# A change to a kernel

A Trainium2 kernel in raw Bass. Each change is traced through the code before it is run; then its result is given, and at the end why.

## The inputs

From the reference program:

~~~python
kernel_name = 'mk_dlrm_tower_d1_rec_r8_3e0854'
~~~

The reference program's inputs, by name, type and shape:

~~~text
dense_ctx: float32 [2048, 16]
ids: int32 [2048, 27]
tbl_0: float32 [1250, 128]
tbl_1: float32 [12500, 128]
tbl_2: float32 [125000, 128]
tbl_3: float32 [1250, 128]
tbl_4: float32 [1000, 128]
tbl_5: float32 [1250, 128]
tbl_6: float32 [12500, 128]
tbl_7: float32 [12500, 128]
tbl_8: float32 [12500, 128]
tbl_9: float32 [1250, 128]
tbl_10: float32 [1250, 128]
tbl_11: float32 [1250, 128]
tbl_12: float32 [1000, 128]
tbl_13: float32 [12500, 128]
tbl_14: float32 [12500, 128]
tbl_15: float32 [1250, 128]
tbl_16: float32 [1000, 128]
tbl_17: float32 [1250, 128]
tbl_18: float32 [12500, 128]
tbl_19: float32 [1000, 128]
tbl_20: float32 [12500, 128]
tbl_21: float32 [1250, 128]
tbl_22: float32 [1000, 128]
tbl_23: float32 [1250, 128]
tbl_24: float32 [1250, 128]
tbl_25: float32 [1000, 128]
tbl_26: float32 [1250, 128]
W_top1: float32 [367, 512]
b_top1: float32 [512]
W_top2: float32 [512, 256]
b_top2: float32 [256]
W_top3: float32 [256, 1]
~~~

## The kernel

This version passes the check below. Lines that stand in the diff are not repeated here, as marked.

~~~python
from contextlib import ExitStack
import concourse.bass as bass
from concourse import mybir
ALU = mybir.AluOpType
ACT = mybir.ActivationFunctionType
F32 = mybir.dt.float32
F32R = mybir.dt.float32r
F16 = mybir.dt.float16
I32 = mybir.dt.int32
P = 128
DMA = 16
# ... lines 12 to 25 stand in the diff
        for j in range(i + 1, F):
            pair[i, j] = len(pair)
    order = [pair[min(i, (i + s) % F), max(i, (i + s) % F)]
             for s in range(F // 2, 0, -1) for i in range(F - 1, -1, -1)]
    return order + list(range(len(pair), rows))
def dlrm_tower(nc, dense_ctx, ids, tables, W1, b1, W2, b2, W3, out):
    batch, F = ids.shape
    D = tables[0].shape[1]
    ND = dense_ctx.shape[1]
    H1, H2 = W1.shape[1], W2.shape[1]
    TILES = batch // P
    UT = 2
    UNITS = TILES // UT
    UB = UT * P
    GROUP = 4
    QP = P // GROUP
    PAIRS = F * (F - 1) // 2
    K1 = -(-(PAIRS + ND) // P)
    C1, C2 = H1 // P, H2 // P
    assert D == P and F <= QP and PAIRS + ND == W1.shape[0] and TILES % UT == 0
    TG = [[f0 + step * n for n in range(count)] for f0, step, count in GATHERED]
    NT = len(TG)
    TH = NT // 2
    assert NT % 2 == 0 and sorted(sum(TG, []) + list(ONEHOT)) == list(range(F))
    slot_of = {f: n for n, f in enumerate(sum(TG, []))}
    NF = len(slot_of)
    NO = len(ONEHOT)
    VR = SPLIT_ROWS
    chunks = [tables[f].shape[0] // VR for f in ONEHOT]
    first_chunk = [sum(chunks[:n]) for n in range(NO)]
    CMAX = max(chunks)
    kinds = sorted(set(chunks))
    RP = NO // 2
    CH = CMAX // 2
    assert all(tables[f].shape[0] % (2 * VR) == 0 and tables[f].shape[0] < 2048 for f in ONEHOT)
# ... lines 61 to 67 stand in the diff
    DRAM_ROWS = F * (S + 2 * F)
    Z_START = F * F - S * F - (F - 1)
    z_parts = [(c, min(P, PAIRS - c * P)) for c in range(K1)]
    dense_row = PAIRS - (K1 - 1) * P
    assert 0 < dense_row and dense_row + ND <= P
# ... lines 73 to 85 stand in the diff
        def bank(name):
            return ctx.enter_context(nc.psum_tensor(name, [P, 4, P], F32))
        def sem(name):
# ... lines 89 to 95 stand in the diff
        W1_sb = [sb(f"W1_sb{n}", [P, K1, H1], F32R) for n in range(2)]
        W2_sb = [sb(f"W2_sb{n}", [P, C1, H2], F32R) for n in range(2)]
        W3_sb = [sb(f"W3_sb{n}", [P, C2], F32R) for n in range(2)]
        W3_raw = sb("W3_raw", [P, C2])
# ... lines 100 to 111 stand in the diff
        Gs_all = sb("Gs_all", [P, F, P])
        Gs = [Gs_all[P // UT * u:P // UT * u + F, :, :] for u in range(UT)]
# ... lines 114 to 119 stand in the diff
        W2_raw = whole[:, 0:C1 * H2].rearrange("p (c n) -> p c n", c=C1)
        Z = whole[:, 0:K1 * UB].rearrange("p (c b) -> p c b", c=K1)
        hidden = whole[:, K1 * UB:(K1 + 2) * UB].rearrange("p (n b) -> p n b", n=2)
        Zs = [sb(f"Zs{n}", [P, K1, UB], F32R) for n in range(2)]
        h1 = [sb(f"h1_{n}", [P, C1, UB], F32R) for n in range(2)]
# ... lines 125 to 132 stand in the diff
            return flat(b)[:, n * UB:(n + 1) * UB]
        ids_landed = sem("ids_landed")
        dense_landed = sem("dense_landed")
        bias_landed = sem("bias_landed")
        cleared = sem("cleared")
# ... lines 138 to 144 stand in the diff
        W_landed = [sem(f"W{n}_landed") for n in (1, 2, 3)]
        W_high = sem("W_high")
        W_low = sem("W_low")
        idx_ready = sem("idx_ready")
        gathered = [sem(f"gathered{q}") for q in range(NT)]
        slot_free = sem("slot_free")
        rows_t_done = sem("rows_t_done")
        rows_t_dve = sem("rows_t_dve")
        rows_t_act = sem("rows_t_act")
# ... lines 154 to 167 stand in the diff
        z_low = sem("z_low")
        m_done = sem("m_done")
        relu_done = sem("relu_done")
        relu_low = sem("relu_low")
        y_ready = sem("y_ready")
        out_landed = sem("out_landed")
        block = ctx.enter_context(nc.Block())
        def wait_since(eng, semaphore, count):
# ... lines 176 to 182 stand in the diff
        def quarter(n):
            table = n // 4 * 2 + n % 2
            count = chunks[table] // 2
            return table, n // 2 % 2 * count, count
        def weight_rows(c):
            return min(P, W1.shape[0] - c * P)
        @block.sync
        def _(sp):
            sp.dma_start(ids_sb[:], ids.rearrange("(p t) f -> p t f", t=TILES)).then_inc(ids_landed, DMA)
            def load_quarter(n):
                table, c0, count = quarter(n)
                if n >= RAW:
                    sp.wait_ge(low_ready, n - RAW + 1)
                sp.dma_start(raw[n % RAW][:, 0:count, :],
                             tables[ONEHOT[table]].rearrange("(p c) d -> p c d", p=VR)[:, c0:c0 + count, :])\
                  .then_inc(raw_landed[n % RAW], DMA)
            load_quarter(0)
            sp.dma_start(rows[:, :, QP:], dense_ctx.rearrange("(p t) f -> p t f", t=TILES)).then_inc(dense_landed, DMA)
            for n in range(1, RAW):
                load_quarter(n)
            with nc.allow_non_contiguous_dma("vectors, once"):
# ... lines 204 to 209 stand in the diff
            sp.wait_ge(rows_t_act, RG)
# ... lines 211 to 223 stand in the diff
                    dst = bass.AP(tensor=scratch.tensor, offset=scratch.offset + start * P,
                                  ap=[[(F - 1) * P, i1 - i0], [F * P, j1 - j0], [1, P]])
                    sp.dma_start(dst, Gs[u][i0:i1, F - j1:F - j0, :]).then_inc(rows_landed[u], DMA)
                if not first:
                    sp.wait_ge(z_low, i)
                sp.dma_start(Z[dense_row:dense_row + ND, K1 - 1, u * P:(u + 1) * P], denseT[:, bass.ts(t, 1), :])\
                  .then_inc(z_landed[u], DMA)
                sp.wait_ge(rows_landed[u], DMA * len(BLOCKS) * (i + 1))
                for c, n in z_parts:
                    start = Z_START + c * P
                    sp.dma_start(Z[0:n, c, u * P:(u + 1) * P], spread_rows[u][start:start + n, :])\
# ... lines 235 to 243 stand in the diff
        @block.gpsimd
        def _(pool):
            def gather_tile(i, u, first):
                t = UT * i + u
                pool.wait_ge(idx_ready, t + 1)
                pool.sem_inc(slot_free, 1)
                for q, group in enumerate(TG):
                    if not first:
                        pool.wait_ge(t_done, NT * (t - 1) + q + 1)
                        pool.sem_inc(slot_free, 1)
                    for f in group:
                        pool.indirect_dma_start(
                            E[:, slot_of[f], :], None, tables[f],
                            bass.IndirectOffsetOnAxis(ap=idx[:, u, f:f + 1], axis=0),
                        ).then_inc(gathered[q], DMA)
            pool.memset(ident[:], 0.0).then_inc(cleared, 1)
            pool.wait_ge(cleared, 1)
            pool.affine_select(out=ident[:], in_=ident[:], compare_op=ALU.not_equal, fill=1.0, base=0,
                               pattern=[[-1, P]], channel_multiplier=1).then_inc(ident_ready, 1)
            for n, c in enumerate(kinds):
                pool.iota(number[n][:], pattern=[[1, c]], base=0, channel_multiplier=c).then_inc(numbers_made, 1)
            gather_tile(0, 0, True)
            gather_tile(0, 1, False)
            with pool.Fori(1, UNITS) as i:
                for u in range(UT):
                    gather_tile(i, u, False)
        @block.tensor
        def _(pe):
            pe.wait_ge(ident_ready, 1)
            pe.wait_ge(rows_ready, 1)
            pe.wait_ge(dense_landed, DMA)
            for g in range(RG):
                for n in range(4):
                    last = pe.transpose(row_banks[g][0:QP + ND, n, :], rows[:, 4 * g + n, :], ident[:])
                last.then_inc(rows_t_done, 1)
            def T(i, u, q, first):
                t = UT * i + u
                pe.wait_ge(gathered[q], DMA * len(TG[q]) * (t + 1))
                if q >= 2 or not first:
                    pe.wait_ge(et_act if q % 2 else et_dve, TH * t + q // 2)
                else:
                    pe.wait_ge(rows_t_dve, RG)
                    pe.wait_ge(rows_t_act, RG)
# ... lines 287 to 298 stand in the diff
                pe.wait_ge(onehot_ready, n + 1)
                if first:
                    pe.wait_ge(low_ready, 2 * h + 2)
# ... lines 302 to 312 stand in the diff
                    for c in range(count):
                        chunk = first_chunk[table] + count * (h % 2) + c
                        for part in (high, low):
                            last = pe.matmul(half(banks[k], 0), part[:, chunk, :], onehot[h % 2][:, k, c, :],
# ... lines 317 to 324 stand in the diff
                    pe.wait_ge(et_dve, TH * t + TH)
# ... lines 326 to 333 stand in the diff
                    moving = ET[:, u, b:b + GROUP, 0:F]
                    last = pe.matmul(flat(psG[s % 2])[:, m * GROUP * F:(m + 1) * GROUP * F],
                                     stationary, moving, start=True, stop=True)
                last.then_inc(g_done, 1)
            def min_units(n):
                return min(n, UNITS) if isinstance(n, int) else n
            def products(out_, weights, values, begins, ends):
                for w, v in ((0, 0), (0, 1), (1, 0)):
# ... lines 342 to 387 stand in the diff
            unit(1)
            with pe.Fori(2, UNITS - 1) as i:
                unit(i)
            unit(UNITS - 1, last_unit=True)
            for s in range(NS):
# ... lines 393 to 399 stand in the diff
            [(W2_raw, W2_sb, lambda w: w[:, :, :])],
            [(W3_raw, W3_sb, lambda w: w[:, :])],
        ]
        def copy_et(eng, copy, i, u, q, first, done):
            t = UT * i + u
            f0, step, count = GATHERED[q]
            eng.wait_ge(t_done, NT * t + q + 1)
            if not first:
# ... lines 408 to 446 stand in the diff
                dve.wait_ge(high_ready, n + 1)
                dve.tensor_tensor(low[:, c0:c0 + count, :], raw[n % RAW][:, 0:count, :],
                                  high[:, c0:c0 + count, :].bitcast(F32), ALU.subtract).then_inc(low_ready, 1)
# ... lines 450 to 463 stand in the diff
                for raw_w, parts, shape in weight_parts[n]:
                    dve.wait_ge(W_high, n + 1)
                    last = dve.tensor_tensor(shape(parts[1]), shape(raw_w), shape(parts[0]).bitcast(F32), ALU.subtract)
                last.then_inc(W_low, 1)
            def split_z_low(i):
                dve.wait_ge(z_high, i + 1)
                for cs, n in z_pieces:
                    last = dve.tensor_tensor(Zs[1][0:n, cs, :], Z[0:n, cs, :], Zs[0][0:n, cs, :].bitcast(F32),
                                             ALU.subtract)
                last.then_inc(z_low, 1)
            def hidden_low(i, m):
                h, n = (h1, m) if m < C1 else (h2, m - C1)
                dve.wait_ge(relu_done, RELUS * i + m + 1)
                dve.tensor_tensor(h[1][:, n, :], hidden[:, m % 2, :], h[0][:, n, :].bitcast(F32), ALU.subtract)\
                   .then_inc(relu_low, 1)
            dve.wait_ge(numbers_made, len(kinds) + 1)
            for h in range(2):
                split_low(2 * h)
# ... lines 482 to 514 stand in the diff
                            write_y(i - 1)
                if first:
                    split_weights_low(1)
                    split_weights_low(2)
            def next_indices(i, u, last_unit):
                if not last_unit:
                    dve.wait_ge(t_done, NT * (UT * i + u) + NT)
                    dve.tensor_copy(idx[:, u:u + 1, :], ids_sb[:, bass.ts(UT * (i + 1) + u, 1), :])\
                       .then_inc(idx_ready, 1)
            def write_y(i):
                dve.wait_ge(m_done, MS * i + MS)
                dve.tensor_copy(y_sb[:, :, bass.ds(UT * i, UT)].rearrange("o p t -> o t p"),
                                half(psO[0], 0)[0:1, :].rearrange("o (t p) -> o t p", t=UT)).then_inc(y_ready, 1)
            unit(0, first=True)
            unit(1)
# ... lines 530 to 542 stand in the diff
            def split_high(n):
                table, c0, count = quarter(n)
                c0 += first_chunk[table]
                act.wait_ge(raw_landed[n % RAW], DMA * (n // RAW + 1))
                act.copy(high[:, c0:c0 + count, :], raw[n % RAW][:, 0:count, :]).then_inc(high_ready, 1)
            def copy_o(i, r, first):
                act.wait_ge(o_done, 2 * RP * i + 2 * r + 2)
                if not first:
                    act.wait_ge(g_done, NS * UT * i)
                for k in range(2):
# ... lines 553 to 571 stand in the diff
                    last = act.copy(shape(parts[0]), shape(raw_w))
                last.then_inc(W_high, 1)
            def split_z_high(i):
                for u in range(UT):
                    act.wait_ge(z_landed[u], ZD * i + ZD)
                wait_since(act, m_done, MS * (i - 1) + C1)
                for cs, n in z_pieces:
                    last = act.copy(Zs[0][0:n, cs, :], Z[0:n, cs, :])
                last.then_inc(z_high, 1)
            split_high(0)
            split_high(1)
# ... lines 583 to 594 stand in the diff
                        if first and n + 2 < 2 * RP:
                            split_high(2 * n + 4)
# ... lines 597 to 617 stand in the diff
            split_weights_high(2)
            act.wait_ge(bias_landed, 2 * DMA)
            unit(1)
            with act.Fori(2, UNITS - 1) as i:
# ... lines 622 to 633 stand in the diff
    from concourse.bass_utils import run_bass_kernel_spmd
    nc = bacc.Bacc("TRN2", target_bir_lowering=False, num_devices=1)
    arrays, aps = {}, {}
    for name, value in inputs.items():
        if name == "W_top1":
            value = np.asarray(value)[weight_order(inputs["ids"].shape[1], value.shape[0])]
        arrays[f"in_{name}"] = np.ascontiguousarray(value)
        a = arrays[f"in_{name}"]
        aps[name] = nc.dram_tensor(f"in_{name}", a.shape, mybir.dt.from_np(a.dtype), kind="ExternalInput").ap()
    batch, features = inputs["ids"].shape
    out = nc.dram_tensor("y_out", (batch, 1), F32, kind="ExternalOutput").ap()
    dlrm_tower(nc, aps["dense_ctx"], aps["ids"], [aps[f"tbl_{f}"] for f in range(features)],
               aps["W_top1"], aps["b_top1"], aps["W_top2"], aps["b_top2"], aps["W_top3"], out)
    result = run_bass_kernel_spmd(nc, [arrays], core_ids=[0])
    return result.results[0]["y_out"]
~~~

## The check

Each version is built for the chip and then run in the instruction-level simulator with its race detector on. The run must end, and the outputs must be finite and agree with the reference within bounds. A version can fail by a data race, a semaphore race, a deadlock, NaN or inf, wrong values, a read of memory that it has not written, or a refusal by the build. The simulator fills memory that was never written with NaN and refuses most reads of bytes that still belong to an earlier tile.

## Change 1, to the kernel above

~~~diff
--- before.py
+++ after.py
@@ -12,14 +12,6 @@
 SPLIT_ROWS = 125
 ONEHOT = (4, 12, 16, 19, 22, 25, 24, 26)
 GATHERED = ((0, 1, 4), (5, 1, 4), (9, 1, 3), (13, 1, 3), (17, 3, 3), (18, 3, 2))
-def spread(few, many):
-    steps, taken = [], 0
-    for n, step in enumerate(few):
-        steps.append(step)
-        upto = len(many) * (n + 1) // len(few)
-        steps += many[taken:upto]
-        taken = upto
-    return steps
 def weight_order(F, rows):
     pair = {}
     for i in range(F):
@@ -61,7 +53,6 @@
     assert NO % 4 == 0 and all(chunks[2 * r] == chunks[2 * r + 1] for r in range(RP))
     SG = 4
     NS = P // GROUP // SG
-    VQ, AQ = (0,), (1, 2, 3)
     S = F // 2
     assert F % 2 and S * F == PAIRS
     BLOCKS = ((0, S + 1, 1, F, 0), (S + 1, F, S + 2, F, 0), (S + 1, F, 0, S, 1))
@@ -73,13 +64,17 @@
     ZD = DMA * (K1 + 1)
     MS = C1 + C2 + 1
     RELUS = C1 + C2
-    g_steps = [("G", s) for s in range(NS)]
-    o_steps = [("O", h) for h in range(2 * RP)]
-    t_steps = [("T", q) for q in range(NT)]
-    PHASE_A = spread(t_steps, g_steps + o_steps[:RP + 1] + [("Z", 0)] + o_steps[RP + 1:])
-    PHASE_B = [(step[0], int(step[1])) for step in
-               "T0 M0 M1 G0 G1 T1 M2 G2 M3 T2 G3 G4 T3 M4 G5 M5 G6 T4 G7 M6 T5".split()]
-    assert sorted(PHASE_B) == sorted(g_steps + t_steps + [("M", m) for m in range(MS)])
+    def steps(line):
+        return [(step[0], int(step[1])) for step in line.split()]
+    PHASE_A = steps("T0 O0 G0 G1 G2 T1 G3 G4 O1 G5 T2 G6 G7 O2 T3 O3 O4 T4 O5 O6 T5 Z0 O7")
+    PHASE_B = steps("T0 M0 M1 G0 G1 T1 M2 G2 M3 T2 G3 H0 G4 T3 M4 G5 M5 G6 T4 G7 M6 T5 H1")
+    FIRST_A = steps("O0 O1 T0 T1 O2 T2 O3 T3 O4 T4 O5 T5 O6 O7")
+    FIRST_B = steps("T0 G0 G1 T1 G2 H0 G3 T2 G4 H1 G5 T3 G6 T4 G7 T5")
+    every = sorted([("O", h) for h in range(2 * RP)] + [("T", q) for q in range(NT)] * 2 +
+                   [("G", s) for s in range(NS)] + [("H", 0), ("H", 1)])
+    assert sorted(FIRST_A + FIRST_B) == every
+    assert sorted(PHASE_A + PHASE_B) == sorted(every + [("G", s) for s in range(NS)] +
+                                               [("M", m) for m in range(MS)] + [("Z", 0)])
     with ExitStack() as ctx:
         def sb(name, shape, dt=F32):
             return ctx.enter_context(nc.sbuf_tensor(name, shape, dt))
@@ -89,7 +84,7 @@
             return ctx.enter_context(nc.semaphore(name))
         ids_sb = sb("ids_sb", [P, TILES, F], I32)
         idx = sb("idx", [P, UT, F], I32)
-        idsT = sb("idsT", [F, TILES, P], F16)
+        idsT = sb("idsT", [NO, TILES, P], F16)
         wide = sb("wide", [P, TILES * P])
         denseT = wide[0:ND, :].rearrange("d (t p) -> d t p", t=TILES)
         y_sb = wide[QP:QP + 1, :].rearrange("o (p t) -> o p t", t=TILES)
@@ -100,12 +95,11 @@
         b1_sb = sb("b1_sb", [P, C1])
         b2_sb = sb("b2_sb", [P, C2])
         ident = sb("ident", [P, P])
-        select = sb("select", [F, NO, VR], F16)
         number = [sb(f"number{c}", [VR, c], I32) for c in kinds]
         numberf = [sb(f"numberf{c}", [VR, c]) for c in kinds]
         high = sb("high", [VR, sum(chunks), D], F32R)
         low = sb("low", [VR, sum(chunks), D], F32R)
-        index = sb("index", [VR, 2, 2, UB])
+        index = sb("index", [VR, NO, UB], F16)
         onehot = [sb(f"onehot{n}", [VR, 2, CH, UB], F32R) for n in range(2)]
         E = sb("E", [P, NF, D])
         ET = sb("ET", [P, UT, P, QP])
@@ -114,6 +108,7 @@
         RAW = F // CH
         raw = [Gs_all[0:VR, n * CH:(n + 1) * CH, :] for n in range(RAW)]
         spread_rows = [nc.dram_tensor(f"spread_rows{u}", [DRAM_ROWS, P], F32, kind="Internal").ap() for u in range(UT)]
+        ids_rows = nc.dram_tensor("ids_rows", [UNITS, NO * UB], F16, kind="Internal").ap()
         whole = sb("whole", [P, K1 * H1])
         rows = whole[:, 0:TILES * (QP + ND)].rearrange("p (t c) -> p t c", t=TILES)
         W1_raw = whole[:, :].rearrange("p (c n) -> p c n", c=K1)
@@ -125,8 +120,8 @@
         h2 = [sb(f"h2_{n}", [P, C2, UB], F32R) for n in range(2)]
         psT = [bank(f"psT{n}") for n in range(2)]
         psG = [bank(f"psG{n}") for n in range(2)]
-        psR = [bank(f"psR{n}") for n in range(2)]
         psO = [bank(f"psO{n}") for n in range(2)]
+        psM = [bank(f"psM{n}") for n in range(2)]
         def flat(b):
             return b[:, :, :].rearrange("p a b -> p (a b)")
         def half(b, n):
@@ -138,7 +133,6 @@
         ident_ready = sem("ident_ready")
         numbers_made = sem("numbers_made")
         rows_ready = sem("rows_ready")
-        select_ready = sem("select_ready")
         raw_landed = [sem(f"raw_landed{n}") for n in range(RAW)]
         high_ready = sem("high_ready")
         low_ready = sem("low_ready")
@@ -154,14 +148,13 @@
         t_done = sem("t_done")
         et_dve = sem("et_dve")
         et_act = sem("et_act")
-        r_done = sem("r_done")
-        index_ready = sem("index_ready")
+        ids_written = sem("ids_written")
+        index_landed = sem("index_landed")
         onehot_ready = sem("onehot_ready")
         o_done = sem("o_done")
         o_copied = sem("o_copied")
         g_done = sem("g_done")
-        gs_dve = sem("gs_dve")
-        gs_act = sem("gs_act")
+        gs_copied = sem("gs_copied")
         rows_landed = [sem(f"rows_landed{u}") for u in range(UT)]
         z_landed = [sem(f"z_landed{u}") for u in range(UT)]
         z_high = sem("z_high")
@@ -176,7 +169,7 @@
             if not (isinstance(count, int) and count <= 0):
                 eng.wait_ge(semaphore, count)
         row_banks = [psT[0], psT[1], psG[0], psG[1]]
-        o_banks = [psO, psG]
+        o_banks = [psO, psM]
         RG = TILES // 4
         assert RG == len(row_banks)
         QUARTERS = 2 * NO
@@ -204,6 +197,20 @@
                 sp.dma_start(W3_raw[:], W3.rearrange("(c p) n -> p (c n)", p=P)).then_inc(W_landed[2], DMA)
                 sp.dma_start(b1_sb[:], b1.rearrange("(c p) -> p c", p=P)).then_inc(bias_landed, DMA)
                 sp.dma_start(b2_sb[:], b2.rearrange("(c p) -> p c", p=P)).then_inc(bias_landed, DMA)
+            def write_ids(g0, g1):
+                sp.wait_ge(rows_t_dve, g1)
+                t0, t1 = 4 * g0, 4 * g1
+                sp.dma_start(ids_rows[t0 // UT:t1 // UT, :].rearrange("i (k b) -> k i b", k=NO),
+                             idsT[:, t0:t1, :].rearrange("k (i u) p -> k i (u p)", u=UT)).then_inc(ids_written, DMA)
+            def load_index(i, first=False):
+                if not first:
+                    sp.wait_ge(onehot_ready, 2 * RP * i)
+                sp.dma_start(index[:].rearrange("v k b -> v (k b)"),
+                             ids_rows[bass.ds(i, 1), :].to_broadcast([VR, NO * UB])).then_inc(index_landed, DMA)
+            write_ids(0, 1)
+            sp.wait_ge(ids_written, DMA)
+            load_index(0, True)
+            write_ids(1, RG)
             for n in range(RAW, QUARTERS):
                 load_quarter(n)
             sp.wait_ge(rows_t_dve, RG)
@@ -211,13 +218,14 @@
             for c in range(K1):
                 n = weight_rows(c)
                 sp.dma_start(W1_raw[0:n, c, :], W1[c * P:c * P + n, :]).then_inc(W_landed[0], DMA)
+            sp.wait_ge(ids_written, 2 * DMA)
+            load_index(1)
             sp.wait_ge(W_low, 1)
             sp.dma_start(W2_raw, W2.rearrange("(c p) n -> p c n", p=P)).then_inc(W_landed[1], DMA)
             sp.wait_ge(W_low, 2)
             def scatter_tile(i, u, first):
                 t = UT * i + u
-                sp.wait_ge(gs_dve, NS * t + NS)
-                sp.wait_ge(gs_act, NS * t + NS)
+                sp.wait_ge(gs_copied, NS * t + NS)
                 for i0, i1, j0, j1, wrap in BLOCKS:
                     scratch = spread_rows[u]
                     start = F * F - (j1 - 1 - i0 + wrap * F) * F - i0
@@ -235,9 +243,12 @@
                       .then_inc(z_landed[u], DMA)
             for u in range(UT):
                 scatter_tile(0, u, True)
-            with sp.Fori(1, UNITS) as i:
+            with sp.Fori(1, UNITS - 1) as i:
+                load_index(i + 1)
                 for u in range(UT):
                     scatter_tile(i, u, False)
+            for u in range(UT):
+                scatter_tile(UNITS - 1, u, False)
             sp.wait_ge(y_ready, UNITS)
             sp.dma_start(out.rearrange("b o -> o b"), y_sb.rearrange("o p t -> o (p t)")).then_inc(out_landed, DMA)
             sp.wait_ge(out_landed, DMA)
@@ -287,12 +298,7 @@
                 for n, f in enumerate(TG[q]):
                     last = pe.transpose(psT[q % 2][:, n, :], E[:, slot_of[f], :], ident[:])
                 last.then_inc(t_done, 1)
-            def R(i, r):
-                for n in range(2):
-                    last = pe.matmul(half(psR[r % 2], n)[0:VR, :], select[:, 2 * r + n, :], idsT[:, bass.ts(i, UT), :],
-                                     start=True, stop=True)
-                last.then_inc(r_done, 1)
-            def O(i, h, first, last_unit):
+            def O(i, h, first):
                 n = 2 * RP * i + h
                 r = h // 2
                 banks = o_banks[r % 2]
@@ -302,11 +308,9 @@
                 if h % 2 == 0:
                     wait_since(pe, o_copied, RP * i + r - 1)
                     if r == 0:
+                        wait_since(pe, y_ready, i - 1)
+                    if r == 1:
                         wait_since(pe, relu_done, RELUS * (i - 1))
-                        wait_since(pe, y_ready, i - 1)
-                    if r == 1 and not first:
-                        pe.wait_ge(gs_dve, NS * UT * i)
-                        pe.wait_ge(gs_act, NS * UT * i)
                 count = chunks[2 * r] // 2
                 for k in range(2):
                     table = 2 * r + k
@@ -317,8 +321,6 @@
                                              start=(h % 2 == 0 and c == 0 and part is high),
                                              stop=(h % 2 == 1 and c == count - 1 and part is low))
                 last.then_inc(o_done, 1)
-                if h % 2 and (r + 2 < RP or not last_unit):
-                    R(i + (r + 2) // RP, (r + 2) % RP)
             def G(i, u, s, first):
                 t = UT * i + u
                 if s == 0:
@@ -326,8 +328,7 @@
                     pe.wait_ge(et_act, TH * t + TH)
                     pe.wait_ge(o_copied, RP * i + RP)
                 if not (first and s < 2):
-                    pe.wait_ge(gs_dve, NS * t + s - 1)
-                    pe.wait_ge(gs_act, NS * t + s - 1)
+                    pe.wait_ge(gs_copied, NS * t + s - 1)
                 for m in range(SG):
                     b = GROUP * (s * SG + m)
                     stationary = ET[:, u, b:b + GROUP, :].rearrange("d b f -> d (b f)")
@@ -342,46 +343,45 @@
                     last = pe.matmul(out_, weights(w), values(v), start=(begins and (w, v) == (0, 0)),
                                      stop=(ends and (w, v) == (1, 0)))
                 return last
-            def M(i, m):
+            def M(i, m, tail=False):
                 if m == 0:
                     pe.wait_ge(z_low, i + 1)
-                    pe.wait_ge(o_copied, RP * min_units(i + 2) - 1)
-                elif m >= 2:
+                    pe.wait_ge(o_copied, RP * min_units(i + 2))
+                if m >= 2 or tail:
                     pe.wait_ge(relu_done, RELUS * i + m - 1)
-                if m in (C1, C1 + C2):
-                    pe.wait_ge(relu_low, RELUS * i + m)
                 if m < C1:
                     for c in range(K1):
                         n = weight_rows(c)
-                        last = products(half(psO[m % 2], 0), lambda w: W1_sb[w][0:n, c, m * P:(m + 1) * P],
+                        last = products(half(psM[m % 2], 0), lambda w: W1_sb[w][0:n, c, m * P:(m + 1) * P],
                                         lambda v: Zs[v][0:n, c, :], c == 0, c == K1 - 1)
                 elif m < C1 + C2:
                     for c in range(C1):
-                        last = products(half(psO[m % 2], 0), lambda w: W2_sb[w][:, c, (m - C1) * P:(m - C1 + 1) * P],
+                        if m == C1:
+                            pe.wait_ge(relu_low, RELUS * i + c + 1)
+                        last = products(half(psM[m % 2], 0), lambda w: W2_sb[w][:, c, (m - C1) * P:(m - C1 + 1) * P],
                                         lambda v: h1[v][:, c, :], c == 0, c == C1 - 1)
                 else:
+                    if tail:
+                        pe.wait_ge(y_ready, i)
                     for c in range(C2):
+                        pe.wait_ge(relu_low, RELUS * i + C1 + c + 1)
                         last = products(half(psO[0], 0)[0:1, :], lambda w: W3_sb[w][:, c:c + 1],
                                         lambda v: h2[v][:, c, :], c == 0, c == C2 - 1)
                 last.then_inc(m_done, 1)
-            pe.wait_ge(rows_t_dve, RG)
-            pe.wait_ge(select_ready, 1)
-            R(0, 0)
-            R(0, 1)
             def unit(i, first=False, last_unit=False):
-                for step, n in PHASE_A:
+                for step, n in FIRST_A if first else PHASE_A:
                     if step == "T":
                         T(i, 0, n, first)
                     elif step == "O":
-                        O(i, n, first, last_unit)
-                    elif step == "G" and not first:
+                        O(i, n, first)
+                    elif step == "G":
                         G(i - 1, 1, n, False)
-                for step, n in PHASE_B:
+                for step, n in FIRST_B if first else PHASE_B:
                     if step == "T":
                         T(i, 1, n, False)
                     elif step == "G":
                         G(i, 0, n, first)
-                    elif not (first or last_unit):
+                    elif step == "M" and not last_unit:
                         M(i - 1, n)
             unit(0, first=True)
             pe.wait_ge(W_low, 3)
@@ -393,7 +393,7 @@
                 G(UNITS - 1, 1, s, False)
             for i in (UNITS - 2, UNITS - 1):
                 for m in range(MS):
-                    M(i, m)
+                    M(i, m, i == UNITS - 1)
         z_pieces = [(slice(0, K1 - 1), P), (slice(K1 - 1, K1), weight_rows(K1 - 1))]
         weight_parts = [
             [(W1_raw, W1_sb, lambda w, cs=cs, n=n: w[0:n, cs, :]) for cs, n in z_pieces],
@@ -408,39 +408,37 @@
                 eng.wait_ge(g_done, NS * (t - UT) + NS)
             dst = ET[:, u, :, f0:f0 + step * (count - 1) + 1:step].rearrange("d p f -> d f p")
             copy(dst, psT[q % 2][:, 0:count, :]).then_inc(done, 1)
-        def copy_gs(eng, copy, i, u, s, quarters, done):
+        def copy_gs(act, i, u, s):
             t = UT * i + u
             if s == 0:
-                wait_since(eng, rows_landed[u], DMA * len(BLOCKS) * i)
-            eng.wait_ge(g_done, NS * t + s + 1)
-            for g in quarters:
+                wait_since(act, rows_landed[u], DMA * len(BLOCKS) * i)
+            act.wait_ge(g_done, NS * t + s + 1)
+            for g in range(GROUP):
                 block = flat(psG[s % 2])[QP * g:QP * g + F, g * F:]
                 src = bass.AP(tensor=block.tensor, offset=block.offset + F - 1,
                               ap=[list(block.ap[0]), [GROUP * F, SG], [-1, F]])
                 dst = Gs[u][:, :, s * SG * GROUP:(s + 1) * SG * GROUP]\
                     .rearrange("i j (n c) -> i n j c", c=GROUP)[:, :, :, g]
-                last = copy(dst, src)
-            last.then_inc(done, 1)
+                last = act.copy(dst, src)
+            last.then_inc(gs_copied, 1)
         @block.vector
         def _(dve):
-            dve.memset(rows[:, :, F:QP], 0.0)
+            dve.memset(rows[:, :, NO:QP], 0.0)
             dve.wait_ge(ids_landed, DMA)
             for u in range(UT):
                 dve.tensor_copy(idx[:, u, :], ids_sb[:, u, :]).then_inc(idx_ready, 1)
-            dve.tensor_copy(rows[:, :, 0:F], ids_sb[:]).then_inc(rows_ready, 1)
+            for r in range(RP):
+                f0, f1 = ONEHOT[2 * r:2 * r + 2]
+                last = dve.tensor_copy(rows[:, :, 2 * r:2 * r + 2], ids_sb[:, :, f0:f1 + 1:f1 - f0])
+            last.then_inc(rows_ready, 1)
             dve.memset(ET[:, :, :, F:], 0.0)
-            dve.wait_ge(ident_ready, 1)
-            for k, f in enumerate(ONEHOT):
-                last = dve.tensor_copy(select[:, k, :], ident[0:F, f:f + 1].to_broadcast([F, VR]))
-            last.then_inc(select_ready, 1)
             dve.wait_ge(numbers_made, len(kinds))
             for n in range(len(kinds)):
                 last = dve.tensor_copy(numberf[n][:], number[n][:])
             last.then_inc(numbers_made, 1)
             for g in range(RG):
                 dve.wait_ge(rows_t_done, g + 1)
-                dve.tensor_scalar(idsT[:, 4 * g:4 * g + 4, :], row_banks[g][0:F, :, :], 2047.0, None, ALU.min)\
-                   .then_inc(rows_t_dve, 1)
+                dve.tensor_copy(idsT[:, 4 * g:4 * g + 4, :], row_banks[g][0:NO, :, :]).then_inc(rows_t_dve, 1)
             def split_low(n):
                 table, c0, count = quarter(n)
                 c0 += first_chunk[table]
@@ -450,14 +448,14 @@
             def H(i, h, first=False):
                 n = 2 * RP * i + h
                 r = h // 2
-                dve.wait_ge(index_ready, RP * i + r + 1)
+                dve.wait_ge(index_landed, DMA * i + DMA)
                 if not first:
                     dve.wait_ge(o_done, n - 1)
                 count = chunks[2 * r] // 2
                 numbers = numberf[kinds.index(chunks[2 * r])]
                 for c in range(count):
                     v = count * (h % 2) + c
-                    last = dve.tensor_scalar(onehot[h % 2][:, :, c, :], index[:, r % 2, :, :],
+                    last = dve.tensor_scalar(onehot[h % 2][:, :, c, :], index[:, 2 * r:2 * r + 2, :],
                                              numbers[:, v:v + 1], None, ALU.is_equal)
                 last.then_inc(onehot_ready, 1)
             def split_weights_low(n):
@@ -482,33 +480,28 @@
                 split_low(2 * h + 1)
                 H(0, h, True)
             def unit(i, first=False, last_unit=False):
-                for step, n in PHASE_A:
+                for step, n in FIRST_A if first else PHASE_A:
                     if step == "T" and n % 2 == 0:
                         copy_et(dve, dve.tensor_copy, i, 0, n, first, et_dve)
                     elif step == "T" and n == NT - 1:
                         next_indices(i, 0, last_unit)
-                    elif step == "O":
-                        if first and n + 2 < 2 * RP:
+                    elif step == "O" and n + 2 < 2 * RP:
+                        if first:
                             split_low(2 * n + 4)
                             split_low(2 * n + 5)
-                        if n + 2 < 2 * RP:
-                            H(i, n + 2)
-                        elif not last_unit:
-                            H(i + 1, n + 2 - 2 * RP)
-                    elif step == "Z" and not first:
+                        H(i, n + 2)
+                    elif step == "Z":
                         split_z_low(i - 1)
-                    elif step == "G" and not first:
-                        copy_gs(dve, dve.tensor_copy, i - 1, 1, n, VQ, gs_dve)
                 if first:
                     split_weights_low(0)
-                for step, n in PHASE_B:
+                for step, n in FIRST_B if first else PHASE_B:
                     if step == "T" and n % 2 == 0:
                         copy_et(dve, dve.tensor_copy, i, 1, n, first, et_dve)
                     elif step == "T" and n == NT - 1:
                         next_indices(i, 1, last_unit)
-                    elif step == "G":
-                        copy_gs(dve, dve.tensor_copy, i, 0, n, VQ, gs_dve)
-                    elif step == "M" and not (first or last_unit):
+                    elif step == "H" and not last_unit:
+                        H(i + 1, n)
+                    elif step == "M" and not last_unit:
                         if n < RELUS:
                             hidden_low(i - 1, n)
                         else:
@@ -530,13 +523,11 @@
             with dve.Fori(2, UNITS - 1) as i:
                 unit(i)
             unit(UNITS - 1, last_unit=True)
-            for s in range(NS):
-                copy_gs(dve, dve.tensor_copy, UNITS - 1, 1, s, VQ, gs_dve)
             for i in (UNITS - 2, UNITS - 1):
-                if i == UNITS - 1:
-                    split_z_low(i)
                 for m in range(RELUS):
                     hidden_low(i, m)
+                if i < UNITS - 1:
+                    split_z_low(i + 1)
                 write_y(i)
         @block.scalar
         def _(act):
@@ -553,19 +544,12 @@
                     last = act.copy(ET[:, :, :, ONEHOT[2 * r + k]],
                                     half(o_banks[r % 2][k], 0).rearrange("d (u p) -> d u p", u=UT))
                 last.then_inc(o_copied, 1)
-            def copy_index(i, r, first=False):
-                n = RP * i + r
-                act.wait_ge(r_done, n + 1)
-                if not first:
-                    act.wait_ge(onehot_ready, 2 * n - 2)
-                act.copy(index[:, r % 2, :, :], flat(psR[r % 2])[0:VR, :].rearrange("v (n b) -> v n b", n=2))\
-                   .then_inc(index_ready, 1)
             def relu(i, m):
                 act.wait_ge(m_done, MS * i + m + 1)
                 wait_since(act, relu_low, RELUS * i + m - 1)
                 h, n, b = (h1, m, b1_sb) if m < C1 else (h2, m - C1, b2_sb)
-                act.activation(h[0][:, n, :], half(psO[m % 2], 0), ACT.Relu, bias=b[:, n:n + 1])
-                act.activation(hidden[:, m % 2, :], half(psO[m % 2], 0), ACT.Relu, bias=b[:, n:n + 1]).then_inc(relu_done, 1)
+                act.activation(h[0][:, n, :], half(psM[m % 2], 0), ACT.Relu, bias=b[:, n:n + 1])
+                act.activation(hidden[:, m % 2, :], half(psM[m % 2], 0), ACT.Relu, bias=b[:, n:n + 1]).then_inc(relu_done, 1)
             def split_weights_high(n):
                 act.wait_ge(W_landed[n], DMA * (K1 if n == 0 else 1))
                 for raw_w, parts, shape in weight_parts[n]:
@@ -583,12 +567,10 @@
             for g in range(RG):
                 act.wait_ge(rows_t_done, g + 1)
                 act.copy(denseT[:, 4 * g:4 * g + 4, :], row_banks[g][QP:QP + ND, :, :]).then_inc(rows_t_act, 1)
-            copy_index(0, 0, True)
             split_high(2)
             split_high(3)
-            copy_index(0, 1, True)
             def unit(i, first=False, last_unit=False):
-                for step, n in PHASE_A:
+                for step, n in FIRST_A if first else PHASE_A:
                     if step == "T" and n % 2:
                         copy_et(act, act.copy, i, 0, n, first, et_act)
                     elif step == "O":
@@ -597,21 +579,18 @@
                             split_high(2 * n + 5)
                         if n % 2:
                             copy_o(i, n // 2, first)
-                            r = n // 2 + 2
-                            if r < RP or not last_unit:
-                                copy_index(i + r // RP, r % RP)
-                    elif step == "Z" and not first:
+                    elif step == "Z":
                         split_z_high(i - 1)
-                    elif step == "G" and not first:
-                        copy_gs(act, act.copy, i - 1, 1, n, AQ, gs_act)
+                    elif step == "G":
+                        copy_gs(act, i - 1, 1, n)
                 if first:
                     split_weights_high(0)
-                for step, n in PHASE_B:
+                for step, n in FIRST_B if first else PHASE_B:
                     if step == "T" and n % 2:
                         copy_et(act, act.copy, i, 1, n, first, et_act)
                     elif step == "G":
-                        copy_gs(act, act.copy, i, 0, n, AQ, gs_act)
-                    elif step == "M" and n < RELUS and not (first or last_unit):
+                        copy_gs(act, i, 0, n)
+                    elif step == "M" and n < RELUS and not last_unit:
                         relu(i - 1, n)
             unit(0, first=True)
             split_weights_high(1)
@@ -622,12 +601,12 @@
                 unit(i)
             unit(UNITS - 1, last_unit=True)
             for s in range(NS):
-                copy_gs(act, act.copy, UNITS - 1, 1, s, AQ, gs_act)
+                copy_gs(act, UNITS - 1, 1, s)
             for i in (UNITS - 2, UNITS - 1):
-                if i == UNITS - 1:
-                    split_z_high(i)
                 for m in range(RELUS):
                     relu(i, m)
+                if i < UNITS - 1:
+                    split_z_high(i + 1)
 def kernel(**inputs):
     import numpy as np
     import concourse.bacc as bacc
~~~

### Trace

1. Hunks in diff order, contents only.
   - `spread` and `VQ, AQ` are removed. Hand-written `PHASE_A/B` and `FIRST_A/B` come in, with sorted asserts.
   - `idsT` shrinks to `[NO, TILES, P]`, `select` goes, and `index` becomes `[VR, NO, UB]` F16. DRAM `ids_rows` is new.
   - Bank pair `psR` goes and `psM` comes. `o_banks` changes from `[psO, psG]` to `[psO, psM]`.
   - Semaphores `select_ready`, `r_done`, `index_ready`, `gs_dve`, `gs_act` go. `ids_written`, `index_landed`, `gs_copied` come.
   - Sync gains `write_ids` and `load_index`, and its loop is reshaped.
   - PE drops `R`. The waits of `O`, `G`, `M` change, and M gets a `tail` form.
   - `copy_gs` is on ACT only, over all four quarters. DVE fills `rows` from ONEHOT columns, and `H` reads `index`.
   - ACT drops `copy_index`; relu reads `psM`; the unit loops follow the new step lists.

2. Constants. `S*F == PAIRS` with 27 features gives F=27, S=13. NO=8, RP=4, NT=6, TH=3, NS=8. `RG == len(row_banks)` gives RG=4, TILES=16, UNITS=8. The M steps run 0 to 6, so MS=7 and C1+C2=6.

3. Step lists. FIRST_A has O0-O7 and T0-T5; FIRST_B has T0-T5, G0-G7, H0, H1; this equals `every`. PHASE_A has T0-T5, O0-O7, G0-G7, Z0; PHASE_B has T, G, M0-M6, H0, H1. The asserts hold. They check membership only, not order.

4. ids path. The column pairs are 4:13:8 = 4,12; 16:20:3 = 16,19; 22:26:3 = 22,25; 24:27:2 = 24,26, which is ONEHOT order. `assert ... shape[0] < 2048` keeps each id exact in fp16, so dropping the 2047 clamp costs nothing here. `write_ids(0, 1)` covers tiles 0-3, rows 0-1 of `ids_rows`; `write_ids(1, RG)` covers rows 2-7. Does `load_index(0)` race with the second write? It reads row 0 only, after `ids_written` 16. `load_index(1)` follows `ids_written` 32. No overlap.

5. `index` reuse. `load_index(i)` waits `onehot_ready` 8i, that is, H(i-1,7) finished. `H` waits `index_landed` 16(i+1). Only one load is ever in flight, so no other increment can satisfy the wait. Iteration 6 of `sp.Fori(1, UNITS - 1)` loads unit 7. Space: `index` is 4096 bytes per partition before (2·2·256·4) and after (8·256·2), and `select` is freed. PSUM holds four pairs of banks, eight in all.

6. Unit 0. Can FIRST_A or FIRST_B block? PE's O(0,h) needs `low_ready` 2h+2 and `onehot_ready` h+1. DVE prepares h=0,1 before the unit and h+2 at each O step, with `H` waiting only for `o_done` n-1. `copy_o` has no g wait while `first`. H(1,0) in FIRST_B needs `load_index(1)`, which sync issues after the quarters and W1 loads, with no wait on later work. ACT's copy of Gs over the `raw` alias follows `g_done`, and PE issued that G after O(0,7), which waited for the last `low_ready`. Unit 0 runs through, leaving `g_done` = 8 and `gs_copied` reaching 8.

7. psM and psO. O with r=1 waits `relu_done` 6(i-1), covering the relus of unit i-2, the last M users of psM. r=0 waits `y_ready` i-1, covering psO[0]. M(i,0) waits `o_copied` 4·`min_units(i + 2)`, at most 32. In the tail, M(7,0) waits `relu_done` 41 (relu(6,4), bank 0) and M(7,1) waits 42; `y_ready` 7 covers the last product. Bank reuse is ordered.

8. `relu_low`: at m=C1 the wait for chunk c is 6i+c+1, one per hidden chunk, and the final M waits 6i+C1+c+1 per chunk. Each matches the `hidden_low` that produces it. No gap.

9. PHASE_A order against ACT. Question: do G and O steps still wait consistently now that they are interleaved? The order is `T0 O0 G0 G1 G2 T1 G3 G4 O1 G5 T2 G6 G7 O2 ...`. ACT walks that list: at a G step it runs `copy_gs(act, i - 1, 1, n)`, and at odd O steps `copy_o(i, n // 2, first)`.
   `copy_o` keeps `if not first: act.wait_ge(g_done, NS * UT * i)`. This protects ET columns of both u halves, which G(i-1,1,·) still reads.

10. Unit 1 by hand, with t = 1 for the G steps.
    - ACT before O1: copies of G0-G4, so `gs_copied` = 8+5 = 13.
    - ACT at O1: `copy_o(1, 0, False)` waits `o_done` 10, then `g_done` 16.
    - `g_done` 16 is the increment of G(0,1,7), the last G of unit 0.
    - PE: `pe.wait_ge(gs_copied, NS * t + s - 1)`. G5 needs 12, which is met. G6 needs 13, which is met. G7 needs 8+7-1 = 14.
    - The 14th increment is ACT's copy of G5, which stands after O1 in ACT's stream.

11. Can anything else supply the 14th increment? `gs_copied` is raised only by `last.then_inc(gs_copied, 1)` in `copy_gs`, and only ACT calls it; each engine has one instruction stream, so the later copy cannot pass the wait. PE stops at `g_done` = 15 with G7 waiting for 14; ACT waits for 16 with `gs_copied` at 13. The cycle is closed. In the old list the G steps all came before the O steps, so the g wait was met there. T2, between G5 and G6, does not help: whether or not it completes, G7 cannot start.

12. Is the wait perhaps among left-out lines? The `copy_o` wait lines and the G wait are both printed, and `unit(1)` is called with `first` False on PE and ACT.

13. Other operands. `H` compares F16 `index` with fp32 `numberf`; the Trainium skill's Vector engine page lets the engine convert stream elements and read a [P,1] scalar at its own dtype. `to_broadcast` on the source repeats reads only, which the Trainium skill's DMA page permits for a source. ACT reads PSUM group 0 at partitions 0 to 26 in bank `psG`, after `g_done`. No earlier fault is found in these.

14. Weighing. The only certain fault is the cycle of step 10: it depends on no timing and is met in the first non-first unit, before any M runs. Races in unit 0 were closed in steps 4 to 6. The expected end is a hang: ACT in `copy_o` and PE in G7 of unit 1 waiting for each other.

Verdict before the run: it deadlocks (chance of passing: 3 in 100).

### Result

The version deadlocked.

~~~text
DeadlockException: Deadlock detected!
simulate(): machine quiescent with 37 timeline(s) still parked — deadlock:
  core 0 I-111: parked on SemWait { wait: SyncWait { sync_type: semaphore, id: 139, ant_name: Some("gs_copied"), wait_mode: sem_ge_imm, wait_value: Some(16), wait_reg: None }, receive_overhead_ns: 0 }
  core 0 I-2354: parked on SemWait { wait: SyncWait { sync_type: semaphore, id: 136, ant_name: Some("o_done"), wait_mode: sem_ge_imm, wait_value: Some(11), wait_reg: None }, receive_overhead_ns: 7 }
  core 0 I-2861: parked on SemWait { wait: SyncWait { sync_type: semaphore, id: 138, ant_name: Some("g_done"), wait_mode: sem_ge_imm, wait_value: Some(16), wait_reg: None }, receive_overhead_ns: 8 }
[cut]
~~~

## Trying a fix

Step 10 found it. `g_done` 16 is ACT in `copy_o(1, 0)`; `gs_copied` 16 is sync's `scatter_tile(0, 1)`, and `o_done` 11 is DVE's `H(1, 4)`. Putting G5 before O1 in `PHASE_A` supplies count 14, keeping the ET guard.

~~~diff
--- before.py
+++ after.py
@@ -67,5 +67,5 @@
     def steps(line):
         return [(step[0], int(step[1])) for step in line.split()]
-    PHASE_A = steps("T0 O0 G0 G1 G2 T1 G3 G4 O1 G5 T2 G6 G7 O2 T3 O3 O4 T4 O5 O6 T5 Z0 O7")
+    PHASE_A = steps("T0 O0 G0 G1 G2 T1 G3 G4 G5 O1 T2 G6 G7 O2 T3 O3 O4 T4 O5 O6 T5 Z0 O7")
     PHASE_B = steps("T0 M0 M1 G0 G1 T1 M2 G2 M3 T2 G3 H0 G4 T3 M4 G5 M5 G6 T4 G7 M6 T5 H1")
     FIRST_A = steps("O0 O1 T0 T1 O2 T2 O3 T3 O4 T4 O5 T5 O6 O7")
~~~

ACT now copies G5 before it waits in `copy_o`, so `gs_copied` reaches 14 in unit 1 and G7 can raise `g_done` to 16. Every later unit repeats this with both counts shifted by 16. The step set and space are unchanged, so the sorted assert holds. The risk is a second fault in PHASE_B, the tail or a reused bank, which the hang hid; the printed waits show none. Chance of passing: 90 in 100.

The patched version passed the check.

The run bears out that one swap in `PHASE_A` closes the cycle: the fault is cured and no check is weakened. It gives up only the place of `O1` between G4 and G5. ACT still waits in `copy_o` until G7 is done, now with the copies of G6 and G7 behind it; `O1` after `G7` would be another place. The patched version was not run on a chip.

## Why change 1 failed

Steps 10 and 11 hold. An engine must not wait for a total whose last increments need work that stands later in its own stream. Here the total is all G steps of the previous unit, and G at s needs s-1 copies of its tile, so ACT's copies up to G5 have to come before `copy_o`.

The `copy_o` wait also stands in the passing kernel, where `spread` put all G steps before any O step.

The rule comes from the code: these are in-order instruction streams and semaphore waits, so a chip would hang too (not run).

The trace in hindsight. Right cause. Steps 10 and 11 decided it, and they hold.

Step 9 is false in "ET columns of both u halves, which G(i-1,1,·) still reads": `copy_o` writes both halves, but `G(i - 1, 1, n)` reads only `ET[:, 1, ...]`. The wait is still needed for that half.

Step 6 is false in "with `H` waiting only for `o_done` n-1": `H` also does `dve.wait_ge(index_landed, DMA * i + DMA)`, as step 5 itself states. Its conclusion for unit 0 stands, since the hang came in unit 1.

The first result settles that PE and ACT run through unit 0. It leaves steps 7 and 8, the `psM` and `relu_low` waits, untested; the patched version keeps those lines and passed.

To carry over. When a change interleaves steps that were grouped before, walk each engine's list through the first steady unit. Check that no step waits for a total whose last increments need work that the same engine issues later.
